# A change to a kernel

A Trainium2 kernel in raw Bass. Each change is traced through the code before it is run; then its result is given, and at the end why.

## The inputs

From the reference program:

~~~python
kernel_name = 'mk_gnn_preln_d2_gnn_r8_4fd009'
~~~

The reference program's inputs, by name, type and shape:

~~~text
x: float32 [1250, 512]
src: int32 [41250]
dst: int32 [41250]
edge_attr_512: float32 [41250, 512]
L0_gnn_W: float32 [512, 512]
L0_gnn_b: float32 [512]
L1_gnn_path_coeffs: float32 [64]
L1_gnn_path_indices: int32 [64, 3]
~~~

## The kernel

This version passes the check below. Parts that the changes do not touch are left out, as marked.

~~~python
import concourse.bass as bass
from concourse import mybir
from contextlib import ExitStack
from itertools import count
def gnn_layers_kernel(nc, x, src, dst, edge_attr, W, bias, coeffs, paths, out):
    fp32, bf16, fp16 = mybir.dt.float32, mybir.dt.bfloat16, mybir.dt.float16
    i32, u32 = mybir.dt.int32, mybir.dt.uint32
    ALU, ACT, AX = mybir.AluOpType, mybir.ActivationFunctionType, mybir.AxisListType
    ds = bass.ds
    P = 128
    N, D = x.shape
    E = edge_attr.shape[0]
    NP = coeffs.shape[0]
    U = 32
    EPS = 1e-5
    C = -(-N // P)
    assert C % 2 == 0
    LAST = N - (C - 1) * P
    K = D // P
    S4 = 4
    M = P // S4
    NORMAL, LAST_ITEM = [7, 7, 7, 6], [7, 7, 6, 6]
    CUT = [[(0, 4), (0, 4), (0, 3), (0, 3)], [(4, 7), (4, 7), (3, 7), (3, 6)]]
    CUT_LAST = [[(0, 4), (0, 4), (0, 3), (0, 3)], [(4, 7), (4, 7), (3, 6), (3, 6)]]
    T = max(NORMAL)
    TI = sum(NORMAL)
    TB = sum(b - a for a, b in CUT[0])
    FULL = E // (P * TI)
    ITEMS = FULL + 1
    SIDES = S4 * ITEMS
    SF = S4 * FULL
    LAST_EDGE = FULL * P * TI
    TAIL = (E - LAST_EDGE) % P
    TR = LAST_ITEM[-1] - 1
    AT_LAST = FULL * TI
    AT_REST = AT_LAST + sum(LAST_ITEM[:-1])
    COLS = AT_REST + TR + 1
    assert (E - LAST_EDGE) // P + 1 == sum(LAST_ITEM) and TAIL > 0
    WINDOWS = N // M + 2
    PLACES = N // P + 2
    TOP = N + 2 * M - P
    FAR, STARTS, SPREADS, TURNS = SIDES, SIDES + ITEMS, SIDES + 2 * ITEMS, SIDES + 3 * ITEMS
    KEPT = SIDES + 4 * ITEMS
    G = 4
    PG = NP // G
    LATE = 14
    SURE = NP - LATE
    EDGE = 10
    assert SURE > (G - 1) * PG
    TURN = 2 * G
    MIX_AT, MIX_LAST = {1: [G - 1], 0: [G - 2], G: [0], 2 * G - 1: [1]}, {1: [G - 1], 0: [G - 2], G: [0], G + 2: [1]}
    MIX_END = [G - 2, G - 1]
    RING = 2 * T
    ROWS_A = 5
    LATER = 4
    DEG_A = 6
    CW = C * P
    AW = CW + M
    KW = C * M
    AWAY = 4096
    EXACT = 256
    EARLY = 3
    PARTS = 3
    AHEAD = 4
    NOWHERE = 8192
    BANK = 512
    SEGS = D // U
    FIELDS = [3, 3, 2]
    WORDS = [-(-NP // 3), -(-NP // 3), PG // 2]
    PAUSES = [PG // 4, 3 * PG // 4]
    def offsets(sizes):
        at = [0]
        for n in sizes:
            at.append(at[-1] + n)
        return at
    SIDE_AT, LAST_AT = offsets(NORMAL), offsets(LAST_ITEM)
    def by_partition(edges):
        items = edges[0:LAST_EDGE].rearrange("(i r) -> i r", r=P * TI)
        views = [items[:, P * SIDE_AT[s]:P * SIDE_AT[s + 1]].rearrange("i (p t) -> p i t", t=n) for s, n in enumerate(NORMAL)]
        for s, n in enumerate(LAST_ITEM[:-1] + [TR]):
            first = LAST_EDGE + P * LAST_AT[s]
            views.append(edges[first:first + P * n].rearrange("(p t) -> p t", t=n))
        return views + [edges[E - TAIL:E].rearrange("(p t) -> p t", t=1)]
    def side_columns(mem, s):
        return mem[:, 0:AT_LAST].rearrange("p (i c) -> p i c", c=TI)[:, :, SIDE_AT[s]:SIDE_AT[s + 1]]
    def last_columns(mem, s):
        return mem[:, AT_LAST + LAST_AT[s]:AT_LAST + LAST_AT[s + 1]]
    def by_column(mem):
        views = [side_columns(mem, s) for s in range(S4)] + [last_columns(mem, s) for s in range(S4 - 1)]
        return views + [mem[:, AT_REST:AT_REST + TR], mem[0:TAIL, AT_REST + TR:COLS]]
    def by_item(mem):
        return mem[:, 0:SF].rearrange("p (i s) -> p i s", s=S4)
    edge_items = edge_attr[0:LAST_EDGE, :].rearrange("(i r) d -> i r d", r=P * TI)
    edge_full = [edge_items[:, P * SIDE_AT[s]:P * SIDE_AT[s + 1], :].rearrange("i (p t) d -> p i (t d)", t=n)
                 for s, n in enumerate(NORMAL)]
    edge_last = []
    for s, n in enumerate(LAST_ITEM[:-1] + [TR]):
        first = LAST_EDGE + P * LAST_AT[s]
        edge_last.append(edge_attr[first:first + P * n, :].rearrange("(p t) d -> p (t d)", t=n))
    edge_tail = edge_attr[E - TAIL:E, :]
    h2_dram = nc.dram_tensor("h2_rows", (N, D), fp32).ap()
    def tiles_before(cut):
        return offsets([b - a for a, b in cut])
    ctx = ExitStack()
    with ctx:
        def sb(name, shape, dt):
            return ctx.enter_context(nc.sbuf_tensor(name, shape, dt))
        def sem(name):
            return ctx.enter_context(nc.semaphore(name))
        x1_mem = sb("x1_mem", [P, S4 * T * D], fp32)
        x2_mem = sb("x2_mem", [P, S4 * T * D], fp32)
        q_mem = sb("q_mem", [P, 2 * TB * PG * U], fp32)
        hot_mem = sb("hot_mem", [P, S4 * T * M], fp32)
        x1 = x1_mem[:, :].rearrange("p (t d) -> p t d", d=D)
        x2 = x2_mem[:, :].rearrange("p (t d) -> p t d", d=D)
        x1_segs, x2_segs = (mem[:, :].rearrange("p (t n u) -> p t n u", n=SEGS, u=U) for mem in (x1_mem, x2_mem))
        q = [q_mem[:, s * TB * PG * U:(s + 1) * TB * PG * U].rearrange("p (t n u) -> p t n u", n=PG, u=U)
             for s in range(2)]
        hot = hot_mem[:, :].rearrange("p (t n) -> p t n", n=M)
        class Carve:
            def __init__(self, mem):
                self.mem, self.at = mem, 0
            def take(self, words):
                self.at += words
                return self.mem[:, self.at - words:self.at]
        in_x2, in_x1, in_q = Carve(x2_mem), Carve(x1_mem), Carve(q_mem)
        w_rows = in_x2.take(K * D).rearrange("p (k n) -> p k n", k=K)
        wT = in_x2.take(K * D).rearrange("p (k n) -> p k n", k=K)
        h1 = in_x2.take(D)
        h1T = in_x2.take(D)
        key_hot = in_x2.take(RING * KW // 2).bitcast(bf16).rearrange("p (r n) -> p r n", r=RING)
        iota_h = in_x2.take(KW // 2).bitcast(fp16)
        row_hot = [hot_mem[:, s * T * P // 2:(s + 1) * T * P // 2].bitcast(bf16).rearrange("p (t n) -> p t n", n=P)
                   for s in range(2)]
        in_agg, in_hot = Carve(x2_mem), Carve(hot_mem)
        in_agg.take(sum(b - a for a, b in CUT[0][0:EARLY]) * D)
        counts_b = in_agg.take(C * CW // 2).bitcast(bf16).rearrange("p (c n) -> p c n", c=C)
        hw = in_x1.take((C + 1) * D).rearrange("p (c n) -> p c n", c=C + 1)
        xs = in_x1.take(C * D).rearrange("p (c n) -> p c n", c=C)
        y = in_x1.take(2 * D).rearrange("p (s n) -> p s n", s=2)
        h2 = in_x1.take(2 * D).rearrange("p (s n) -> p s n", s=2)
        rests = [y[:, 0, :], y[:, 1, :], h2[:, 0, :], h2[:, 1, :]]
        in_idx = Carve(in_x1.take(3 * COLS))
        src_i = in_idx.take(COLS).bitcast(i32)
        src_f = in_idx.take(COLS)
        dst_f = in_idx.take(COLS)
        stats = in_x1.take(C * 6).rearrange("p (c n) -> p c n", c=C)
        mv = in_x1.take(C * 2).rearrange("p (c n) -> p c n", c=C)
        rstd = in_x1.take(C)
        shift = in_x1.take(C)
        deg = in_x1.take(C)
        dis = in_x1.take(C)
        deg_max = in_x1.take(1)
        deg_max_all = in_x1.take(1)
        deg_max_i = in_x1.take(1).bitcast(i32)
        stats2 = in_x1.take(6)
        mv2 = in_x1.take(2)
        rs2 = in_x1.take(2 * 2).rearrange("p (s n) -> p s n", s=2)
        countsT = in_q.take(C * AW).rearrange("p (c n) -> p c n", c=C)
        dst_i = in_q.take(COLS).bitcast(i32)
        first_row = in_q.take(P)
        iota_i = in_x2.take(CW).bitcast(i32)
        spare = Carve(sb("spare", [P, 2740], fp32)[:, :])
        bias_b = spare.take(D)
        src_chunk = spare.take(COLS)
        minus_row = spare.take(COLS)
        src_row = spare.take(COLS)
        tmp_c = spare.take(COLS)
        keys = spare.take(TI)
        in_window = spare.take(TI)
        clamped = spare.take(TI)
        keys_next = spare.take(TI)
        span = spare.take(2 * SIDES)
        span_all = spare.take(2 * SIDES)
        after_counts = Carve(spare.mem)
        after_counts.take(D)
        laid = after_counts.take(5 * NP).rearrange("p (k n) -> p k n", k=5)
        laid_sum = after_counts.take(5 * NP).rearrange("p (k n) -> p k n", k=5)
        running = [after_counts.take(2 * NP) for i in range(2)]
        path_rows = after_counts.take(NP * 3).rearrange("p (n c) -> p n c", c=3)
        after_counts.at = max(after_counts.at, spare.at)
        path_rows_i = after_counts.take(NP * 3).bitcast(i32)
        path_cols_i = after_counts.take(3).bitcast(i32)
        path_vals = after_counts.take(5)
        places = after_counts.take(2)
        path_cols = after_counts.take(3)
        kept = after_counts.take(1)
        partition = after_counts.take(1)
        key_col = after_counts.take(1)
        number = laid[:, 0, :]
        key_row = laid[:, 1, :]
        same = laid[:, 2, :]
        before = laid[:, 3, :]
        first = laid[:, 4, :]
        repeats = laid_sum[:, 0, :]
        merged = laid_sum[:, 1, :]
        place_rows = laid_sum[:, 2:4, :]
        spread = laid_sum[:, 4, :]
        codes = running[0]
        ident = sb("ident", [P, P], fp32)[:, :]
        dst_rel = sb("dst_rel", [P, COLS], fp32)[:, :]
        src_cols = sb("src_cols", [P, COLS], i32)[:, :]
        src_now = sb("src_now", [P, TI], i32)
        iota_f = sb("iota_f", [P, M], fp32)
        shift_w = sb("shift_w", [P, WINDOWS], fp32)
        base_f = sb("base_f", [P, SIDES], fp32)
        meta = sb("meta", [P, KEPT + 1], i32)
        n_kept = meta[0:1, KEPT:KEPT + 1]
        iota_p = sb("iota_p", [P, P], fp32)
        place = sb("place", [P, P], fp32)
        row_of = sb("row_of", [P, ITEMS], fp32)
        over = sb("over", [P, ITEMS], fp32)
        pos = sb("pos", [P, 1], fp32)
        place_tmp = sb("place_tmp", [P, 5], fp32)
        lane = sb("lane", [P, 1], fp32)
        lane_i = sb("lane_i", [P, 1], i32)
        item_f = sb("item_f", [P, 3 * ITEMS], fp32)
        item_i = sb("item_i", [P, 3 * ITEMS], i32)
        pause = sb("pause", [P, 2 * TURN * (M // 2)], fp32)
        coef = sb("coef", [P, NP], fp32)
        packed = sb("packed", [1, sum(WORDS)], i32)
        zeros_b = sb("zeros_b", [1, BANK], bf16)
        rel = sb("rel", [P, 2, TI], fp32)
        S = sb("S", [P, NP * U], fp32)
# ... lines 225 to 233 left out
        psum = ctx.enter_context(nc.psum_tensor("psum", [P, 8 * BANK], fp32))
        ps = [psum[:, i * BANK:(i + 1) * BANK] for i in range(8)]
        key_sums = [psum[:, s * BANK:s * BANK + KW] for s in range(2)]
        MIX = 4
# ... lines 238 to 255 left out
        xs_stored = sem("xs_stored")
        x1_in = [[sem(f"x1_in{j}_{i}") for i in range(2)] for j in range(2)]
        x2_in = [sem(f"x2_in{j}") for j in range(2)]
        x1_last = [[sem(f"x1_last{j}_{i}") for i in range(2)] for j in range(2)]
# ... lines 260 to 269 left out
        def wait_rows(eng, landed, turn, n):
            for sem_of, tiles in zip(landed, (n // 2, n - n // 2)):
                eng.wait_ge(sem_of, turn * (16 * tiles) + 16 * tiles)
        def agg_bank(c):
            return c if c < AHEAD else 4 + c % 4
        def group(turn, s):
            return turn * TURN + TURN + s + 1
        def group_before(turn, s):
            return turn * TURN + s + 1
        def item_turns(eng, item, turns, body, bases=False):
            at = None
            if bases:
                at = [eng.value_load(meta[0:1, ds(item * S4 + s, 1)], min_val=0, max_val=N) for s in range(S4)]
            far = eng.value_load(meta[0:1, ds(item + SIDES, 1)], min_val=0, max_val=N - 1)
            with eng.Fori(0, (far >> 5) + 1) as window:
                turn = eng.snap(turns, min_val=0, max_val=ITEMS * WINDOWS - 1)
                body(window, turn, at)
                eng.reg_add(turns, turns, 1)
        def product_turns(eng, item, turns, body):
            many = eng.value_load(meta[0:1, ds(item + TURNS, 1)], min_val=1, max_val=WINDOWS * PLACES)
            with eng.Fori(0, many) as again:
                turn = eng.snap(turns, min_val=0, max_val=ITEMS * WINDOWS * PLACES - 1)
                body(again, turn)
                eng.reg_add(turns, turns, 1)
        def placed_turns(eng, item, turns, body):
            far = eng.value_load(meta[0:1, ds(item + FAR, 1)], min_val=0, max_val=N - 1)
            spread = eng.value_load(meta[0:1, ds(item + SPREADS, 1)], min_val=1, max_val=PLACES)
            with eng.Fori(0, (far >> 5) + 1) as window:
                with eng.Fori(0, spread) as n:
                    turn = eng.snap(turns, min_val=0, max_val=ITEMS * WINDOWS * PLACES - 1)
                    body(window, n, turn)
                    eng.reg_add(turns, turns, 1)
        def keep_rows(eng, rows, at, window):
            for s in range(S4):
                eng.reg_mov(rows[s], at[s] + window * M)
                eng.reg_alu(rows[s], rows[s], N, ALU.min)
        def all_turns(turns):
            return {"val": turns, "min_val": 1, "max_val": ITEMS * WINDOWS}
        def all_placed(turns):
            return {"val": turns, "min_val": 1, "max_val": ITEMS * WINDOWS * PLACES}
        def counter(eng, name, start=0):
            r = eng.alloc_register(name)
            eng.reg_mov(r, start)
            return r
        unpacked = count(0)
        def unpack(eng, word, field, fields, base):
            r = eng.alloc_register(f"offset{next(unpacked)}")
            if field:
                eng.reg_alu(r, word, base ** field, ALU.python_divide)
                word = r
            if field < fields - 1:
                eng.reg_alu(r, word, base, ALU.python_mod)
            return eng.snap(r, donate=True, min_val=0, max_val=base - U)
        block = ctx.enter_context(nc.Block())
        @block.sync
        def _(sp):
# ... lines 326 to 336 left out
            def load(item, turn):
                for j in range(2):
                    at = tiles_before(CUT[j])
                    sp.wait_ge(multiplied, group_before(turn, j * G + G - 1))
                    if j:
                        wait_rows(sp, x1_in[0], turn, TB)
                    for s in range(S4):
                        if j == 0 and s == EARLY:
                            sp.wait_ge(agg_summed, C)
                        a, b = CUT[j][s]
                        to = x2_mem[:, (j * TB + at[s]) * D:(j * TB + at[s + 1]) * D]
                        sp.dma_start(to, edge_full[s][:, ds(item, 1), a * D:b * D].rearrange("p b n -> p (b n)")
                                     ).then_inc(x2_in[j], 16)
            def load_last(again, turn):
                for j in range(2):
                    at = tiles_before(CUT_LAST[j])
                    sp.wait_ge(multiplied, group_before(turn, j * G + G - 1))
                    if j:
                        wait_rows(sp, x1_last[0], again, tiles_before(CUT_LAST[0])[-1])
                    for s in range(S4):
                        a, b = CUT_LAST[j][s]
                        first = j * TB + at[s]
                        n = min(b, TR if s == S4 - 1 else b) - a
                        sp.dma_start(x2_mem[:, first * D:(first + n) * D], edge_last[s][:, a * D:(a + n) * D]).then_inc(x2_last[j], 16)
# ... lines 361 to 380 left out
        def _(pool):
# ... lines 382 to 439 left out
            def step(ins):
                steps[0] += 1
                ins.then_inc(path_step, 1)
                pool.wait_ge(path_step, steps[0])
            def scalar(o, a, v, op):
                step(nc.gpsimd.tensor_scalar(o, a, v, None, op))
            def both(o, a, b, op):
                step(nc.gpsimd.tensor_tensor(o, a, b, op))
            def count_before(flags):
                a, b = running
                step(nc.gpsimd.memset(a, 0.0))
                step(nc.gpsimd.memset(b, 0.0))
                step(nc.gpsimd.tensor_copy(a[:, NP + 1:2 * NP], flags[:, 0:NP - 1]))
                shift = 1
                while shift < NP:
                    both(b[:, NP:2 * NP], a[:, NP:2 * NP], a[:, NP - shift:2 * NP - shift], ALU.add)
                    a, b = b, a
                    shift *= 2
                return a[:, NP:2 * NP]
# ... lines 459 to 504 left out
            def pack(word, codes, count, fields, base):
                grid = codes.rearrange("p (w f) -> p w f", f=fields)
                for f in reversed(range(fields - 1)):
                    step(nc.gpsimd.tensor_scalar(grid[:, :, f + 1:f + 2], grid[:, :, f + 1:f + 2], float(base), None, ALU.mult))
                    both(grid[:, :, f:f + 1], grid[:, :, f:f + 1], grid[:, :, f + 1:f + 2], ALU.add)
                step(nc.gpsimd.tensor_copy(packed[0:1, word:word + count].rearrange("p (w f) -> p w f", f=1), grid[:, :, 0:1]))
# ... lines 511 to 532 left out
            def add_rows(turn):
                row = pool.snap(row_before, min_val=0, max_val=TOP)
                pool.wait_ge(out_added, turn * 16 + 16)
                pool.wait_ge(acc_ready, turn + 1)
                pool.sem_inc(pool_steps, 1)
                pool.dma_start(out[ds(row, P), :], acc[:, :], accum_op=ALU.add).then_inc(out_added, 16)
            def gather(j, tiles, landed):
                for t in tiles:
                    now = src_now[:, j * TB + t:j * TB + t + 1].bitcast(u32)
                    pool.indirect_dma_start(x1[:, j * TB + t, :], None, h2_dram[:, :],
                                            bass.IndirectOffsetOnAxis(ap=now, axis=0)).then_inc(landed, 16)
            def gather_turn(item, n_place, start, turn, cuts, landed):
                col = item * TI
                for j in range(2):
                    n = tiles_before(cuts[j])[-1]
                    pool.wait_ge(multiplied, group_before(turn, j * G))
                    pool.sem_inc(pool_steps, 1)
                    nc.gpsimd.tensor_copy(src_now[:, j * TB:j * TB + n], src_cols[:, ds(col, n)]).then_inc(idx_copied, 1)
                    col = col + n
                    pool.wait_ge(idx_copied, turn * 2 + j + 1)
# ... lines 553 to 559 left out
            def gather_item(item, cuts, landed):
                start = pool.value_load(meta[0:1, ds(item + STARTS, 1)], min_val=0, max_val=TOP)
                placed_turns(pool, item, turn_count, lambda w, n, turn: gather_turn(item, n, start, turn, cuts, landed))
            with pool.Fori(0, ITEMS - 1) as item:
                gather_item(item, CUT, x1_in)
            gather_item(ITEMS - 1, CUT_LAST, x1_last)
            total = pool.snap(**all_placed(turn_count))
            pool.wait_ge(out_added, total * 16 + 16)
        @block.vector
        def _(dve):
            chain = [0]
            def link(ins):
                chain[0] += 1
                ins.then_inc(v_chain, 1)
                dve.wait_ge(v_chain, chain[0])
            def reduce_sides(to, columns, op):
                for s in range(S4):
                    nc.vector.tensor_reduce(by_item(to)[:, :, s], side_columns(columns, s), AX.X, op)
                    last = nc.vector.tensor_reduce(to[:, SF + s:SF + s + 1], last_columns(columns, s), AX.X, op)
                return last
# ... lines 580 to 600 left out
            last_item = [ap[:, AT_LAST:COLS].rearrange("p (i c) -> p i c", i=1) for ap in (src_cols, src_i)]
            for (to, cols), cuts, sizes in ((full_items, CUT, NORMAL), (last_item, CUT_LAST, LAST_ITEM)):
                first, n = offsets(sizes), 0
                for cut in cuts:
# ... lines 605 to 635 left out
            def add_counts(s, half, used):
                row = dve.snap(rows[s], min_val=0, max_val=N)
                dve.wait_ge(hots_used, used)
                dve.wait_ge(counts_added, half + 1)
                to = countsT[:, :, ds(row, M)]
                nc.vector.tensor_tensor(to, key_sums[s % 2].rearrange("p (c n) -> p c n", n=M), to,
                                        ALU.add).then_inc(counts_added, 1)
# ... lines 643 to 740 left out
            def segment(p, which):
                r = dve.alloc_register(f"segment{next(unpacked)}")
                word, below = words[p // FIELDS[0]], SEGS ** (2 * (p % FIELDS[0]) + which)
                if below > 1:
                    dve.reg_alu(r, word, below, ALU.python_divide)
                    word = r
                if below * SEGS < SEGS ** (2 * FIELDS[0]):
                    dve.reg_alu(r, word, SEGS, ALU.python_mod)
                return dve.snap(r, donate=True, min_val=0, max_val=SEGS - 1)
            def product(s, first, tiles, p):
                a, b = segment(p, 0), segment(p, 1)
                return nc.vector.tensor_tensor(q[s % 2][:, 0:tiles, p % PG:p % PG + 1, :], x1_segs[:, first:first + tiles, ds(a, 1), :],
                                               x2_segs[:, first:first + tiles, ds(b, 1), :], ALU.mult)
            def late_products(s, first, tiles, p):
                if p < NP:
                    with dve.If(kept_n > p):
                        late_products(s, first, tiles, p + 2)
                        for m in range(p, min(p + 2, NP)):
                            product(s, first, tiles, m)
            def product_slot(turn, s, block, first, tiles):
                dve.wait_ge(summed, group(turn, s - 2))
                dve.sem_inc(vector_steps, 1)
                if block == G - 1:
                    late_products(s, first, tiles, SURE)
                for p in range(block * PG, min((block + 1) * PG, SURE)):
                    last = product(s, first, tiles, p)
                    if p % PG in PAUSES:
                        cell = (2 * s + PAUSES.index(p % PG)) * (M // 2)
                        nc.vector.memset(pause[:, cell:cell + M // 2], 0.0)
                last.then_inc(multiplied, 1)
            def product_turn(again, turn, next_item):
                for j in range(2):
                    n = tiles_before(CUT[j])[-1]
                    wait_rows(dve, x1_in[j], turn, n)
                    dve.wait_ge(x2_in[j], turn * (16 * S4) + 16 * S4)
                    for g in range(G):
                        product_slot(turn, j * G + g, g, j * TB, n)
                        if j and g == 0:
                            many_next = item_turn_count(next_item)
                return many_next
            def product_last(again, turn):
                for j in range(2):
                    n = tiles_before(CUT_LAST[j])[-1]
                    wait_rows(dve, x1_last[j], again, n)
                    dve.wait_ge(x2_last[j], again * (16 * (S4 + j)) + 16 * (S4 + j))
                    for g in range(G):
                        product_slot(turn, j * G + g, g, j * TB, n)
            def item_turn_count(item):
                return dve.value_load(meta[0:1, TURNS + item:TURNS + item + 1], min_val=1, max_val=WINDOWS * PLACES)
# ... lines 790 to 805 left out
        def _(act):
# ... lines 807 to 827 left out
            def save_features(c):
                act.wait_ge(hw_summed, c + 1)
                to = hw[:, c, :] if isinstance(c, int) else hw[:, ds(c, 1), :].rearrange("p c d -> p (c d)")
                nc.scalar.activation(to, ps[7], ACT.Copy).then_inc(hw_saved, 1)
            def normalise(c):
                act.wait_ge(h1_transposed, c + 1)
                nc.scalar.activation(h1, xs[:, ds(c, 1), :].rearrange("p c d -> p (c d)"), ACT.Relu,
                                     bias=shift[:, ds(c, 1)], scale=rstd[:, ds(c, 1)]).then_inc(h1_ready, 1)
            def save_transposed(c):
                act.wait_ge(h1_transposed, c + 2)
                act.wait_ge(hw_summed, c + 1)
                nc.scalar.activation(h1T, ps[6], ACT.Copy).then_inc(h1T_ready, 1)
            def row_hot_turn(item, window, turn, sizes):
                first = offsets(sizes)
                for s in range(S4):
                    act.wait_ge(hots_used, turn * TI + (SIDE_AT[S4 - 1] if s == 0 else TI + first[s - 1]))
                    n = min(ROWS_A, sizes[s])
                    for t in range(n):
                        last = nc.scalar.activation(row_hot[s % 2][:, t, :], iota_h[:, 0:P], ACT.Abs,
                                                    bias=minus_row[:, ds(item * TI + (first[s] + t), 1)])
                    last.then_inc(a_chain0, 1)
                    act.wait_ge(a_chain0, turn * S4 + (s + 1))
                    nc.scalar.activation(row_hot[s % 2][:, 0:n, :], row_hot[s % 2][:, 0:n, :], ACT.Relu, scale=-1.0,
                                         bias=1.0).then_inc(rows_ready, 1)
# ... lines 852 to 859 left out
            save_features(C)
            total = act.snap(**all_turns(turn_count))
            act.wait_ge(counts_added, total * S4 + 2)
            for c in range(DEG_A):
                nc.scalar.activation(counts_b[:, c, :], countsT[:, c, 0:CW], ACT.Copy, accum_out=deg[:, c:c + 1]).then_inc(degrees_ready, 1)
            act.wait_ge(var_ready, 2)
            nc.scalar.activation(dis, dis, ACT.Sqrt).then_inc(root_ready, 1)
            for c in range(C + 1):
                if c < C:
                    act.wait_ge(g_ready, 3 + c)
                    nc.scalar.activation(parts[0][c], hw[:, c + 1, :], ACT.Copy).then_inc(parts_in[0], 1)
                m = c - 1
                if m >= 0:
                    act.wait_ge(rest_ready, m + 1)
                    nc.scalar.activation(parts[1][m], rests[m % 4], ACT.Copy).then_inc(parts_in[1], 1)
            act.wait_ge(parts_in[2], C)
            for c in range(C):
                rows = P if c < C - 1 else LAST
                act.wait_ge(agg_summed, c + 1)
                nc.scalar.activation(y[:, c % 2, :], ps[agg_bank(c)], ACT.Relu, scale=dis[:, c:c + 1]).then_inc(y_ready, 1)
                act.wait_ge(var_ready, c + 3)
                nc.scalar.activation(rs2[:, c % 2, 0:1], rs2[:, c % 2, 0:1], ACT.Sqrt).then_inc(root_ready, 1)
                act.wait_ge(xs_ready, 5 * c + 5)
                if c >= 2:
                    act.wait_ge(h2_stored[c % 2], 16 * (c // 2))
                nc.scalar.activation(h2[:, c % 2, :], xs[:, c, :], ACT.Relu, bias=rs2[:, c % 2, 1:2],
                                     scale=rs2[:, c % 2, 0:1]).then_inc(h2_ready, 1)
                act.dma_start(out[c * P:c * P + rows, :], xs[0:rows, c, :]).then_inc(xs_stored, 16)
                act.wait_ge(h2_ready, c + 1)
                act.dma_start(h2_dram[c * P:c * P + rows, :], h2[0:rows, c % 2, :]).then_inc(h2_stored[c % 2], 16)
            act.wait_ge(paths_ready, 1)
            slots = [act.alloc_register(f"slots_{n}") for n in range(WORDS[2])]
            act.load(slots, packed[0:1, WORDS[0] + WORDS[1]:sum(WORDS)])
            act.sem_inc(a_chain1, 4)
            act.wait_ge(items_ready, 2)
            turn_count = counter(act, "act_turn1")
            def place_sums(item, window, n, turn):
                v, late, shift_by, away = (place_tmp[:, i:i + 1] for i in range(4))
                def chain(step):
                    act.wait_ge(p_chain, turn * 6 + step)
                    act.sem_inc(scalar_steps, 1)
                nc.scalar.activation(v, row_of[:, ds(item, 1)], ACT.Identity, bias=shift_w[:, ds(window, 1)])
                nc.scalar.activation(shift_by, shift_w[:, ds(n * (P // M), 1)], ACT.Relu, bias=over[:, ds(item, 1)]).then_inc(p_chain, 1)
                chain(1)
                nc.scalar.activation(late, shift_w[:, ds(n * (P // M), 1)], ACT.Identity, scale=-1.0, bias=v).then_inc(p_chain, 1)
                chain(2)
                nc.scalar.activation(away, late, ACT.Relu, scale=-1.0).then_inc(p_chain, 1)
                chain(3)
                nc.scalar.activation(v, away, ACT.Identity, scale=float(AWAY), bias=late).then_inc(p_chain, 1)
                chain(4)
                nc.scalar.activation(pos[:, :], shift_by, ACT.Identity, bias=v).then_inc(p_chain, 1)
                chain(5)
                nc.scalar.activation(place[:, :], iota_p[:, :], ACT.Abs, scale=-1.0, bias=pos[:, :]).then_inc(p_chain, 1)
                chain(6)
                nc.scalar.activation(place[:, :], place[:, :], ACT.Relu, scale=-1.0, bias=1.0)
            def distances(item, window, turn, n):
                act.wait_ge(a_chain1, turn * 4 + 4)
                nc.scalar.activation(rel[:, 0, 0:n], dst_rel[:, ds(item * TI, n)], ACT.Identity, scale=-1.0).then_inc(a_chain1, 1)
                act.wait_ge(a_chain1, turn * 4 + 5)
                nc.scalar.activation(rel[:, 1, 0:n], rel[:, 0, 0:n], ACT.Identity,
                                     bias=shift_w[:, ds(window, 1)]).then_inc(a_chain1, 1)
                act.wait_ge(a_chain1, turn * 4 + 6)
            def destinations(cut, j, sizes, turn):
                at, first = tiles_before(cut), offsets(sizes)
                hots = hot[:, j * TB:j * TB + at[-1], :]
                for s in range(len(cut)):
                    for t in range(*cut[s]):
                        k = first[s] + t
                        last = nc.scalar.activation(hots[:, at[s] + t - cut[s][0], :], iota_f[:, :], ACT.Abs, bias=rel[:, 1, k:k + 1])
                last.then_inc(a_chain1, 1)
                act.wait_ge(a_chain1, turn * 4 + (7 + j))
                nc.scalar.activation(hots, hots, ACT.Relu, scale=-1.0, bias=1.0).then_inc(hot_ready, 1)
            def save(block):
                for p in range(block * PG, (block + 1) * PG):
                    if p < SURE:
                        sums = psum[:, p * U:(p + 1) * U]
                    else:
                        n = p - (NP - PG)
                        sums = psum[:, ds(unpack(act, slots[n // 2], n % 2, 2, NP * U), U)]
                    last = nc.scalar.activation(S[:, p * U:(p + 1) * U], sums, ACT.Copy, scale=coef[:, p:p + 1])
                last.then_inc(saved, 1)
            def save_last_block(turn):
                act.wait_ge(summed, group_before(turn, 2 * G - 1))
                save(G - 1)
            def save_mixed(turn):
                act.wait_ge(mixed, turn + 1)
                act.wait_ge(out_added, turn * 16 + 16)
                nc.scalar.activation(acc[:, :], ps[MIX], ACT.Copy).then_inc(acc_ready, 1)
            def sum_turn(item, window, n_place, turn, cuts, sizes):
                distances(item, window, turn, sum(sizes))
                act.wait_ge(summed, group_before(turn, G - 1))
                destinations(cuts[0], 0, sizes, turn)
                save_last_block(turn)
                destinations(cuts[1], 1, sizes, turn)
                save_mixed(turn)
                place_sums(item, window, n_place, turn)
                for block in range(G - 1):
                    act.wait_ge(summed, group(turn, G + block))
                    save(block)
            act.wait_ge(summed, TURN)
            nc.scalar.activation(place[:, :], acc[:, 0:P], ACT.Copy)
            save(G - 2)
            with act.Fori(0, ITEMS - 1) as item:
                placed_turns(act, item, turn_count, lambda w, n, turn: sum_turn(item, w, n, turn, CUT, NORMAL))
            placed_turns(act, ITEMS - 1, turn_count, lambda w, n, turn: sum_turn(ITEMS - 1, w, n, turn, CUT_LAST, LAST_ITEM))
            total = act.snap(**all_placed(turn_count))
            save_last_block(total)
        @block.tensor
        def _(pe):
            pe.wait_ge(zeros_set, 2)
            pe.sem_inc(counts_added, 1)
            pe.sem_inc(h1_transposed, 1)
            pe.sem_inc(h1T_ready, 1)
            nc.tensor.matmul(ps[7], acc[:, 0:P], acc[:, :], start=True, stop=True).then_inc(hw_summed, 1)
            nc.tensor.matmul(key_sums[1], acc[:, 0:P], acc[:, 0:KW], start=True, stop=True).then_inc(hots_used, TI)
            pe.wait_ge(ident_done, 1)
            pe.wait_ge(w_in, 16)
            for k in range(K):
                if k >= 2:
                    pe.wait_ge(wT_ready, k - 1)
                for o in range(K):
                    last = nc.tensor.transpose(ps[4 + k % 2][:, o * P:(o + 1) * P], w_rows[:, o, k * P:(k + 1) * P], ident)
                last.then_inc(w_transposed, 1)
            pe.wait_ge(meta_ready, 1)
            pe.wait_ge(wT_ready, K)
            pe.wait_ge(small_in, 16)
            turn_count = counter(pe, "pe_turn0")
            def transpose_features(c):
                pe.wait_ge(h1_ready, c + 1)
                pe.wait_ge(h1T_ready, c + 1)
                for k in range(K):
                    last = nc.tensor.transpose(ps[6][:, k * P:(k + 1) * P], h1[:, k * P:(k + 1) * P], ident)
                last.then_inc(h1_transposed, 1)
            def multiply_features(c):
                pe.wait_ge(hw_saved, c + 1)
                nc.tensor.matmul(ps[7], first_row, bias_b, start=True, stop=False)
                pe.wait_ge(h1T_ready, c + 2)
                for k in range(K):
                    last = nc.tensor.matmul(ps[7], h1T[:, k * P:(k + 1) * P], wT[:, k, :], start=False, stop=(k == K - 1))
                last.then_inc(hw_summed, 1)
            def count_turn(turn, sizes):
                first = offsets(sizes)
                for s in range(S4):
                    pe.wait_ge(rows_ready, turn * S4 + (s + 1))
                    pe.wait_ge(counts_added, turn * S4 + (s + 1))
                    for t in range(sizes[s]):
                        n = first[s] + t
                        pe.wait_ge(hots_ready, turn * TI + (n + 1 + TI))
                        nc.tensor.matmul(key_sums[s % 2], row_hot[s % 2][:, t, :], key_hot[:, n % RING, :], start=(t == 0),
                                         stop=(t == sizes[s] - 1)).then_inc(hots_used, 1 if n + 1 < first[-1] else TI - n)
            with pe.Fori(0, C) as item:
                transpose_features(item)
                item_turns(pe, item, turn_count, lambda w, turn, at: count_turn(turn, NORMAL))
                multiply_features(item)
            for item in range(C, ITEMS - 1):
                item_turns(pe, item, turn_count, lambda w, turn, at: count_turn(turn, NORMAL))
            item_turns(pe, ITEMS - 1, turn_count, lambda w, turn, at: count_turn(turn, LAST_ITEM))
            total = pe.snap(**all_turns(turn_count))
            pe.wait_ge(counts_added, total * S4 + 2)
            for n in range(22):
                nc.tensor.matmul(ps[4][0:M, 0:COLS], iota_f[:, :], dst_rel, start=True, stop=True)
            pe.wait_ge(degrees_ready, DEG_A)
            pe.wait_ge(deg_max_known, 1)
            largest = pe.value_load(deg_max_i[0:1, :], min_val=0, max_val=E + 1)
            def aggregate(counts, features):
                def add(c, m):
                    for rhs in features:
                        last = nc.tensor.matmul(ps[agg_bank(c)], counts[:, m, c * P:(c + 1) * P], rhs[m],
                                                start=(m == 0 and rhs is features[0]),
                                                stop=(m == C - 1 and rhs is features[-1]))
                    return last
                for m in range(C):
                    pe.wait_ge(parts_in[2], m + 1)
                    if m >= DEG_A:
                        pe.wait_ge(counts_b_ready, m - DEG_A + 1)
                    for c in range(AHEAD):
                        last = add(c, m)
                        if m == C - 1:
                            last.then_inc(agg_summed, 1)
                for c in range(AHEAD, C):
                    if c >= AHEAD + 4:
                        pe.wait_ge(y_ready, c - 3)
                    for m in range(C):
                        last = add(c, m)
                    last.then_inc(agg_summed, 1)
            with pe.If(largest < EXACT + 1):
                aggregate(counts_b, parts)
            with pe.If(largest > EXACT):
                aggregate(countsT, [[hw[:, c + 1, :] for c in range(C)]])
            pe.wait_ge(y_ready, C)
            turn_count = counter(pe, "pe_turn1")
            for g in range(G):
                last = nc.tensor.matmul(ps[g], zeros_b[:, 0:P], zeros_b[:, :], start=True, stop=True)
            last.then_inc(summed, TURN)
            nc.tensor.matmul(ps[MIX], zeros_b[:, 0:P], zeros_b[:, :], start=True, stop=True)
            pe.wait_ge(items_ready, 2)
            pe.wait_ge(paths_ready, 1)
            kept_n = pe.value_load(n_kept, min_val=SURE, max_val=NP)
            segs = [pe.alloc_register(f"segs_{n}") for n in range(WORDS[1])]
            pe.load(segs, packed[0:1, WORDS[0]:WORDS[0] + WORDS[1]])
            for i in range(2):
                pe.wait_ge(x1_in[0][i], 16 * (TB // 2))
            for n in range(12):
                nc.tensor.matmul(ps[5][0:M, 0:COLS], iota_f[:, :], dst_rel, start=True, stop=True)
            def mix(g, turn):
                if g == 0:
                    pe.wait_ge(acc_ready, turn + 1)
                    nc.tensor.matmul(ps[MIX], zeros_b[:, 0:P], zeros_b[:, :], start=True, stop=True)
                for p in range(g * PG, (g + 1) * PG):
                    at = unpack(pe, segs[p // 3], p % 3, 3, D)
                    last = nc.tensor.matmul(ps[MIX][:, ds(at, U)], place[:, :], S[:, p * U:(p + 1) * U], start=False, stop=True,
                                            skip_group_check=True)
                if g == G - 1:
                    last.then_inc(mixed, 1)
            def sum_slot(turn, s, cut):
                j, at = s // G, tiles_before(cut)
                pe.wait_ge(multiplied, group(turn, s))
                if s == 0:
                    pe.wait_ge(saved, turn * G + 2)
                def add(first, end):
                    for t in range(max(b - a for a, b in cut)):
                        for side, (a, b) in enumerate(cut):
                            if t < b - a:
                                k = at[side] + t
                                last = nc.tensor.matmul(ps[s % G][side * M:(side + 1) * M, first * U:end * U], hot[:, j * TB + k, :],
                                                        q[s % 2][:, k, first:end, :].rearrange("p n u -> p (n u)"),
                                                        start=(j == 0 and t == 0), stop=(j == 1 and t == b - a - 1))
                    return last
                if s % G < G - 1:
                    add(0, PG).then_inc(summed, 1)
                else:
                    with pe.If(kept_n > NP - PG + EDGE):
                        add(EDGE, PG)
                    add(0, EDGE).then_inc(summed, 1)
            def sum_turn(turn, cuts, mix_at):
                for j in range(2):
                    pe.wait_ge(hot_ready, turn * 2 + (j + 1))
                    for s in range(j * G, j * G + G):
                        sum_slot(turn, s, cuts[j])
                        for g in mix_at.get(s, []):
                            if j == 1:
                                pe.wait_ge(saved, turn * G + 3 + g)
                            mix(g, turn)
            with pe.Fori(0, ITEMS - 1) as item:
                product_turns(pe, item, turn_count, lambda again, turn: sum_turn(turn, CUT, MIX_AT))
            product_turns(pe, ITEMS - 1, turn_count, lambda again, turn: sum_turn(turn, CUT_LAST, MIX_LAST))
            total = pe.snap(**all_placed(turn_count))
            for g in MIX_END:
                pe.wait_ge(saved, total * G + (g - G + 3))
                mix(g, total)
_INS = ["x", "src", "dst", "edge_attr_512", "L0_gnn_W", "L0_gnn_b", "L1_gnn_path_coeffs", "L1_gnn_path_indices"]
def kernel(**inputs):
    import numpy as _np
    import concourse.bacc as _bacc
    from concourse import mybir as _mybir
    from concourse.bass_utils import run_bass_kernel_spmd as _run
    nc = _bacc.Bacc("TRN2", target_bir_lowering=False, num_devices=1)
    arrays, args = {}, []
    for name in _INS:
        a = _np.ascontiguousarray(inputs[name])
        arrays[f"in_{name}"] = a
        args.append(nc.dram_tensor(f"in_{name}", a.shape, _mybir.dt.from_np(a.dtype), kind="ExternalInput").ap())
    n, d = arrays["in_x"].shape
    args.append(nc.dram_tensor("out_0", (n + 64, d), _mybir.dt.float32, kind="ExternalOutput").ap())
    gnn_layers_kernel(nc, *args)
    r = _run(nc, [arrays], core_ids=[0])
    return r.results[0]["out_0"][:n]
~~~

## The check

Each version is built for the chip and then run in the instruction-level simulator with its race detector on. The run must end, and the outputs must be finite and agree with the reference within bounds. A version can fail by a data race, a semaphore race, a deadlock, NaN or inf, wrong values, a read of memory that it has not written, or a refusal by the build. The simulator fills memory that was never written with NaN and refuses most reads of bytes that still belong to an earlier tile.

## Change 1, to the kernel above

~~~diff
--- before.py
+++ after.py
@@ -20,8 +20,8 @@
     S4 = 4
     M = P // S4
     NORMAL, LAST_ITEM = [7, 7, 7, 6], [7, 7, 6, 6]
-    CUT = [[(0, 4), (0, 4), (0, 3), (0, 3)], [(4, 7), (4, 7), (3, 7), (3, 6)]]
-    CUT_LAST = [[(0, 4), (0, 4), (0, 3), (0, 3)], [(4, 7), (4, 7), (3, 6), (3, 6)]]
+    CUT = [[(0, 4), (0, 4), (0, 4), (0, 3)], [(4, 7), (4, 7), (4, 7), (3, 6)]]
+    CUT_LAST = [[(0, 4), (0, 4), (0, 4), (0, 3)], [(4, 7), (4, 7), (4, 6), (3, 6)]]
     T = max(NORMAL)
     TI = sum(NORMAL)
     TB = sum(b - a for a, b in CUT[0])
~~~

### Trace

1. The diff has two hunk lines.
   - `CUT`: side 2 moves from (0,3)/(3,7) to (0,4)/(4,7).
   - `CUT_LAST`: side 2 moves from (0,3)/(3,6) to (0,4)/(4,6).
   - Derived from `CUT`: `TB`, the size of `q_mem`, the place of `counts_b`, the halves of x1, x2, `hot` and `src_now`, and all counts on `x1_in` and `x1_last`.

2. New numbers. `CUT[0]` has 4+4+4+3 = 15 tiles (was 14) and `CUT[1]` has 3+3+3+3 = 12 (was 13). The total is still `TI` = 27. `CUT_LAST` gives 15 and 3+3+2+3 = 11, total 26. Each side's two ranges still join at one point, so no tile is lost or doubled.

3. Is any half out of bounds? x1, x2 and `hot` have S4*T = 28 tiles; the second half spans 15..26. `src_now` has 27 columns, and j=1 writes 15:27. In `load_last`, side 3 at j=1 loads `min(b, TR) - a` = 5-3 = 2 tiles, leaving the tail tile as before. In bounds.

4. Space. `activation(acc[:, :], ps[MIX], ...)` together with the store of `acc` into `out` gives D = 512, and `psum[:, p * U:...]` per bank gives PG = 16, NP = 64. `q_mem` grows from 2*14*512 words = 57344 bytes to 61440, which is 4096 more. ITEMS is 12, from `FULL` = 41250 // (128 * 27) = 11.
   Printed totals: x1 and x2 114688, q 61440, hot 3584, spare 10960, S 8192, acc about 2048 (its allocation is left out), and roughly 9100 for the rest. That is about 210000 bytes. The Trainium skill's SBUF page gives about 208 KiB usable, 212992 bytes. What prints fits, by about 3 KB; lines 225 to 233 may allocate more and are not shown.

5. Does the early x2 load still miss `counts_b`? `in_agg.take(sum(... CUT[0][0:EARLY]) * D)` is now 12*512 = 6144 words, and `load` at j=0 reaches tile at[3] = 12 before `sp.wait_ge(agg_summed, C)`. The border moves with the load. Further carving from `in_agg` may sit in lines not shown. The overlap with the bf16 table is closed by the `take` itself.

6. PE sums: at j=0 the sides have 4,4,4,3 tiles, with start at t == 0 for each side; at j=1 they have 3,3,3,3, with stop at t == b-a-1. `q[s % 2]` holds TB = 15 tiles, exactly the j=0 need. The activation in `destinations` enumerates the same `at[s] + t - a` order as PE's `k = at[side] + t`. Values agree.

7. Row waits. `wait_rows` splits n as `(n // 2, n - n // 2)`. For n = 15 that is 7 and 8 tiles, so a turn adds 112 to one semaphore and 128 to the other. DVE at turn 0 waits for 112 and 128, at turn 1 for 224 and 256. The sync engine uses the same helper with TB. For the last item, `x1_last[0]` also gets 7 and 8. The split inside `gather_turn` is partly left out, but 12 or 13 tiles passed through the same helper before, so an uneven split is already served.

8. One wait does not use the helper: PE's `for i in range(2): pe.wait_ge(x1_in[0][i], 16 * (TB // 2))`. With TB = 14 it asked for 112 on each, the full turn-0 total of 7 gathers. With TB = 15 it still asks 16*7 = 112, but `x1_in[0][1]` receives 8 gathers, 128. Is 112 reached at one defined point?

9. `gather` issues each `indirect_dma_start(...).then_inc(landed, 16)` in a loop without a wait between them. Eight gathers are in flight on one semaphore, each with up to 16 engines posting +1. The skill's DMA page states that engines finish independently and that DMAs sharing one semaphore can fill each other's counts. So 112 of 128 may be any mixture; which increments meet the wait is not fixed. Nothing printed orders seven of them before the eighth.

10. Does the early release corrupt data? PE then runs twelve warm-up matmuls into `ps[5]` from `iota_f` and `dst_rel`, neither of which is x1. Its real sums wait on `multiplied`, which DVE raises only after 112 and 128. Values are therefore safe, and there is no hang, since 112 is always reached. The ambiguous wait itself remains, on every schedule, in turn 0.

11. Weighing: tiling, values and row handshakes hold. The unaligned PE wait on `x1_in[0][1]` is a partial threshold over unordered DMA completions, exactly a wait that different increments can meet. A refusal for space or carving in the hidden lines ranks next, as unproved. The forecast is a semaphore race.

Verdict before the run: it fails with a semaphore race (chance of passing: 22 in 100).

### Result

The version failed with a semaphore race.

~~~text
SemaphoreRace: PE (I-34171) waits for semaphore $151 x1_in0_1 >= 112, which can be met by Pool (I-719) (incremented it to 16), Pool (I-722) (incremented it to 32), Pool (I-725) (incremented it to 48), Pool (I-728) (incremented it to 64), Pool (I-731) (incremented it to 80), Pool (I-734) (incremented it to 96), Pool (I-737) (incremented it to 112) and also by Pool (I-722) (incremented it to 32), Pool (I-725) (incremented it to 48), Pool (I-728) (incremented it to 64), Pool (I-731) (incremented it to 80), Pool (I-734) (incremented it to 96), Pool (I-737) (incremented it to 112), Pool (I-740) (incremented it to 128): on hardware the wait may pass after either.
~~~

## Trying a fix

Step 8 found the wait and step 9 its fault: PE asks 16 * (TB // 2) = 112 of x1_in0_1, while Pool's eight gathers, I-719 to I-740, bring 128, so either the first seven or the last seven can meet it. wait_rows at turn 0 asks for 112 and 128.

~~~diff
--- before.py
+++ after.py
@@ -1058,6 +1058,5 @@
             segs = [pe.alloc_register(f"segs_{n}") for n in range(WORDS[1])]
             pe.load(segs, packed[0:1, WORDS[0]:WORDS[0] + WORDS[1]])
-            for i in range(2):
-                pe.wait_ge(x1_in[0][i], 16 * (TB // 2))
+            wait_rows(pe, x1_in[0], 0, TB)
             for n in range(12):
                 nc.tensor.matmul(ps[5][0:M, 0:COLS], iota_f[:, :], dst_rel, start=True, stop=True)
~~~

With TB = 15 the helper waits for 112 on x1_in[0][0] and 128 on x1_in[0][1], the full counts of turn 0, so no gather is left out. Both counts are reached before DVE's first products, which need the same ones, so no deadlock arises. Other printed row waits already use the helper. The remaining risk is the twelfth early x2 tile or the fifteenth x1 tile meeting a left-out early buffer or wait; that is less likely than a pass. Chance of passing: 85 in 100.

The patched version passed the check.

The pass confirms that full counts on both semaphores end the race and that no second fault stood behind it; the patched version was not run on a chip. The patch cures the wait and keeps the change's 15 and 12 tiles. It gives up only the chance for the warm-up matmuls to start before the eighth gather lands. The other printed row waits already use the helper, so no further place needs mending.

## Why change 1 failed

A wait for at least a count of DMA completions, like these gathers', is safe from an increment that it did not count only if that increment is ordered after the wait, or after the increments that it counted. The rule is the checker's, and the Trainium skill's DMA page backs it: the engines of several DMAs finish independently, so a partial count names no particular gather.

In the passing kernel `TB` was 14, so the halved count was the full first-turn total on both semaphores, and no gather of that turn was left over.

On a chip an early pass would only start the twelve warm-up matmuls, which read `iota_f` and `dst_rel`. PE's sums wait for `multiplied`, which DVE raises after its own full waits. So by the code only the checker objects (not run on a chip).

The trace in hindsight. The forecast was right for the right cause, and steps 8 and 9 decided it. The recount agrees with the trace: 15+12 and 15+11 tiles, 7 and 8 gathers, 61440 bytes for q, 12*512 = 6144 words. Step 4's "roughly 9100 for the rest" recounts to about 8200 from the printed tensors with ITEMS at 12. Steps 4 and 5 rest partly on left-out lines, as does the gather split in step 7. The patched version keeps the new `TB` and differs only in the wait, so its pass settles that the space, the carving and the split pass the check. Step 10's claim of safe values follows from DVE's printed waits and was not run on a chip.

To carry over. When a change alters how many increments a semaphore receives, recompute every wait on it, above all one that derives its count by hand. Here the count became odd, and the floor-halved threshold on the semaphore that gets the larger half became a partial count over unordered DMA completions.
